# A change to a kernel

A Trainium2 kernel in Tile for eight cores. Each change is traced through the code before it is run; then its result is given, and at the end why.

## The inputs

From the reference program:

~~~python
kernel_name = 'mk_sandwich_d1_jaxref_r8_66b27e'
_drawn_inputs = setup_float32
def setup_float32(seed: int=0):
    np.random.seed(seed)
    _w = jnp.asarray
    def _L0_attn_setup():
        import jax, jax.numpy as jnp
        import numpy as np
        H = 16
        HD = 64
        W = 128
        G = 32
        EPS = 1e-06
        NEG = -1e+30
        key = jax.random.key(0)
        ks = jax.random.split(key, 7)
        B, S, D = (1, 1024, 128)
        inner = H * HD
        s = 0.02
        return {'x': jax.random.normal(ks[0], (B, S, D), jnp.float32), 'norm_w': jnp.ones((D,), jnp.float32), 'w_q': jax.random.normal(ks[1], (D, inner), jnp.float32) * s, 'w_k': jax.random.normal(ks[2], (D, inner), jnp.float32) * s, 'w_v': jax.random.normal(ks[3], (D, inner), jnp.float32) * s, 'w_out': jax.random.normal(ks[4], (inner, D), jnp.float32) * s, 'scorer_w': jax.random.normal(ks[5], (D, 1), jnp.float32) * s, 'scorer_b': jnp.zeros((1,), jnp.float32)}
    _L0_attn_in = _L0_attn_setup()
    def _L0_ffn_setup():
        import jax, jax.numpy as jnp
        import numpy as np
        NUM_EXPERTS = 8
        CAPACITY = 80
        key = jax.random.key(0)
        ks = jax.random.split(key, 5)
        D, E, F = (128, NUM_EXPERTS, 512)
        inputs = jax.random.normal(ks[0], (2, 256, D), dtype=jnp.float32)
        gate_w = jax.random.normal(ks[1], (D, E), dtype=jnp.float32) * 0.02
        gate_b = jnp.zeros((E,), dtype=jnp.float32)
        w1 = jax.random.normal(ks[2], (E, D, F), dtype=jnp.float32) * 0.02
        b1 = jnp.zeros((E, F), dtype=jnp.float32)
        w2 = jax.random.normal(ks[3], (E, F, D), dtype=jnp.float32) * 0.02
        b2 = jnp.zeros((E, D), dtype=jnp.float32)
        return {'inputs': inputs, 'gate_w': gate_w, 'gate_b': gate_b, 'w1': w1, 'b1': b1, 'w2': w2, 'b2': b2}
    _L0_ffn_in = _L0_ffn_setup()
    _d = {'L0_attn_x': _L0_attn_in['x'], 'L0_attn_norm_w': _L0_attn_in['norm_w'], 'L0_attn_w_q': _L0_attn_in['w_q'], 'L0_attn_w_k': _L0_attn_in['w_k'], 'L0_attn_w_v': _L0_attn_in['w_v'], 'L0_attn_w_out': _L0_attn_in['w_out'], 'L0_attn_scorer_w': _L0_attn_in['scorer_w'], 'L0_attn_scorer_b': _L0_attn_in['scorer_b'], 'L0_ffn_gate_w': _L0_ffn_in['gate_w'], 'L0_ffn_gate_b': _L0_ffn_in['gate_b'], 'L0_ffn_w1': _L0_ffn_in['w1'], 'L0_ffn_b1': _L0_ffn_in['b1'], 'L0_ffn_w2': _L0_ffn_in['w2'], 'L0_ffn_b2': _L0_ffn_in['b2']}
    _x0 = _d['L0_attn_x']
    _d['L0_attn_x'] = jax.random.normal(jax.random.fold_in(jax.random.key(0), 1), (1, 2048, 128), dtype=_x0.dtype)
    del _x0
    return _d
def setup_float32(seed=0):
    import zlib
    import numpy as np
    out = dict(_drawn_inputs(seed))
    spreads = {'L0_attn_norm_w': (1.0, 0.2),
     'L0_ffn_gate_b': (0.0, 0.1),
     'L0_ffn_b1': (0.0, 0.1),
     'L0_ffn_b2': (0.0, 0.1)}
    factors = {'L0_attn_w_q': 3.087, 'L0_attn_w_k': 3.775}
    for name, (base, spread) in spreads.items():
        noise = np.random.default_rng([zlib.crc32(name.encode()), seed]).standard_normal(out[name].shape)
        drawn = base * np.exp(spread * noise) if base else spread * noise
        out[name] = jnp.asarray(drawn.astype(out[name].dtype))
    for name, factor in factors.items():
        out[name] = (out[name] * factor).astype(out[name].dtype)
    return out
def setup_inputs():
    return {k: jnp.asarray(v).astype(jnp.bfloat16) for k, v in setup_float32(0).items()}
~~~

## The kernel

This version passes the check below.

~~~python
import concourse.bass as bass
from concourse import mybir
F32 = mybir.dt.float32
F16 = mybir.dt.float16
BF = mybir.dt.bfloat16
I32 = mybir.dt.int32
ALU = mybir.AluOpType
ACTF = mybir.ActivationFunctionType
AX = mybir.AxisListType
GROUPS = [list(range(8))]
NEG = -1.0e30
TINY = 1.1754943508222875e-38
def input_shard_spec():
    return {"L0_attn_x": (None, ("core_a", "core_b", "hbm"), None)}
def kernel(tc, ins, outs):
    nc = tc.nc
    v, s, g, pe, sp = nc.vector, nc.scalar, nc.gpsimd, nc.tensor, nc.sync
    x = ins["L0_attn_x"][0]
    out = outs[0]
    with tc.sbuf_pool(name="sb", bufs=1) as sb, \
         tc.psum_pool(name="pa", bufs=3) as pa, \
         tc.psum_pool(name="pb", bufs=2) as pb, \
         tc.manual_schedule(engines={mybir.EngineType.PE, mybir.EngineType.Activation, mybir.EngineType.DVE}):
        def T(shape, dt, name):
            return sb.tile(shape, dt, name=name)
        def PA(shape, dt=F32):
            return pa.tile(shape, dt, name="A", tag="A")
        def PB(shape, dt=F32):
            return pb.tile(shape, dt, name="B", tag="B")
        def mm(o_, l_, r_, start, stop=True):
            return pe.matmul(o_, lhsT=l_, rhs=r_, start=start, stop=stop, skip_group_check=True)
        xp = T([128, 2, 128], BF, "xp")
        sp.dma_start(out=xp[:], in_=x.rearrange("(p t) d -> p t d", t=2))
        nwc = T([128, 1], BF, "nwc")
        nwr = T([128, 128], BF, "nwr")
        swr = T([128, 128], BF, "swr")
        s.dma_start(out=nwr[:], in_=ins["L0_attn_norm_w"][:].unsqueeze(0).to_broadcast([128, 128]))
        sp.dma_start(out=swr[:], in_=ins["L0_attn_scorer_w"][:, :].rearrange("d o -> o d").to_broadcast([128, 128]))
        s.dma_start(out=nwc[:], in_=ins["L0_attn_norm_w"][:].unsqueeze(1))
        s.preload_act_table_set("natural_log_exp_and_others")
        gw = T([128, 8], BF, "gw")
        sp.dma_start(out=gw[:], in_=ins["L0_ffn_gate_w"][:, :])
        wk = T([128, 1024], BF, "wk")
        wq = T([128, 1024], BF, "wq")
        wv = T([128, 1024], BF, "wv")
        sp.dma_start(out=wk[:], in_=ins["L0_attn_w_k"][:, :])
        s.dma_start(out=wq[:], in_=ins["L0_attn_w_q"][:, :])
        sp.dma_start(out=wv[:], in_=ins["L0_attn_w_v"][:, :])
        gbr = T([128, 8], BF, "gbr")
        wob = T([128, 8, 128], BF, "wob")
        sp.dma_start(out=wob[:], in_=ins["L0_attn_w_out"][:, :].rearrange("(c p) d -> p c d", p=128))
        sp.dma_start(out=gbr[:], in_=ins["L0_ffn_gate_b"][:].unsqueeze(0).to_broadcast([128, 8]))
        b1 = T([128, 512], BF, "b1")
        b2 = T([80, 8, 128], BF, "b2")
        w1 = T([128, 8, 512], BF, "w1")
        w2 = T([128, 8, 4, 128], BF, "w2")
        eps5 = T([128, 1], F32, "eps5")
        g.memset(eps5[:], 1e-5)
        eps11 = T([128, 1], F32, "eps11")
        g.memset(eps11[:], 1e-11)
        warm_r = T([128, 512], F16, "warm_r")
        v.memset(warm_r[:], 0.0)
        one32 = T([128, 128], F32, "one32")
        v.memset(one32[:], 1.0)
        negt = T([128, 256], F32, "negt")
        v.memset(negt[:], -TINY)
        oneh = T([128, 128], F16, "oneh")
        v.memset(oneh[:], 1.0)
        oneb = T([128, 128], BF, "oneb")
        g.memset(oneb[:], 1.0)
        cand = T([16, 2, 66], F32, "cand")
        v.memset(cand[:], 0.0)
        kgbd = T([128, 8, 64], F16, "kgbd")
        v.memset(kgbd[:], 0.0)
        vg = T([128, 4, 65], F16, "vg")
        id32 = T([128, 128], F32, "id32")
        g.affine_select(out=id32[:], in_=one32[:], compare_op=ALU.is_equal, fill=0.0, base=0,
                        pattern=[[1, 128]], channel_multiplier=-1)
        idb = T([128, 128], BF, "idb")
        g.tensor_copy(out=idb[:], in_=id32[:])
        idh = T([128, 128], F16, "idh")
        g.tensor_copy(out=idh[:], in_=id32[:])
        tie = T([128, 2, 256], F32, "tie")
        for t in range(2):
            g.affine_select(out=tie[:, t], in_=negt[:], compare_op=ALU.is_gt, fill=0.0, base=t,
                            pattern=[[-1, 2], [-2, 128]], channel_multiplier=2)
        bias2 = T([128, 1], F32, "bias2")
        g.memset(bias2[:], 2.0)
        def iota32(shape, pattern, base, cm, name, dt=F32):
            t = T(shape, I32, name + "_i")
            g.iota(t[:], pattern=pattern, base=base, channel_multiplier=cm)
            f = T(shape, dt, name)
            g.tensor_copy(out=f[:], in_=t[:])
            return f
        z16 = T([128, 2, 129], F16, "z16")
        li_ = T([128, 2], I32, "li_")
        g.iota(li_[:], pattern=[[1, 2]], base=0, channel_multiplier=2)
        g.tensor_copy(out=z16[:, :, 128], in_=li_[:])
        slot4 = iota32([128, 4, 32], [[0, 4], [1, 32]], 0, 0, "slot4")
        pid_i = T([1, 1], I32, "pid_i")
        wp = PA([128, 512])
        for _ in range(8):
            mm(wp[:], warm_r[:, 0:128], warm_r[:], True)
        def rsqrt(dst, src, scale, bias, name):
            ln = T([128, 2], F32, name)
            s.activation(out=ln[:], in_=src, func=ACTF.Ln, scale=scale, bias=bias)
            s.activation(out=dst, in_=ln[:], func=ACTF.Exp, scale=-0.5)
            return ln
        def stats(src, name):
            st = T([128, 2, 6], F32, name + "_st")
            mv = T([128, 2, 2], F32, name + "_mv")
            for t in range(2):
                v.bn_stats(out=st[:, t], in_=src[:, t])
            for t in range(2):
                v.bn_aggr(out=mv[:, t], in_=st[:, t])
            return mv
        xTp = PA([128, 256], BF)
        for t in range(2):
            pe.transpose(xTp[:, t * 128:(t + 1) * 128], in_=xp[:, t], identity=idb[:])
        mvx = stats(xp, "xp")
        rz = T([128, 2], F32, "rz")
        rsqrt(rz[:], mvx[:, :, 1], 1.0 + 1e-6, eps11[:, 0:1], "lnz")
        rx = T([128, 2], F32, "rx")
        rsqrt(rx[:], mvx[:, :, 1], 1.0, eps5[:, 0:1], "lnrx")
        ws = T([128, 128], F32, "ws")
        v.tensor_tensor(out=ws[:], in0=nwr[:], in1=swr[:], op=ALU.mult)
        nmr = T([128, 2], F32, "nmr")
        jk = [T([128, 256], F32, "jk0"), T([128, 256], F32, "jk1")]
        dot = T([128, 2], F32, "dot")
        for t in range(2):
            v.scalar_tensor_tensor(out=jk[t][:, 0:128], in0=xp[:, t], scalar=mvx[:, t, 0:1], in1=ws[:], op0=ALU.subtract,
                                   op1=ALU.mult, accum_out=dot[:, t:t + 1])
            if t == 0:
                v.scalar_tensor_tensor(out=nmr[:], in0=mvx[:, :, 0], scalar=-1.0, in1=rz[:], op0=ALU.mult, op1=ALU.mult)
        sc = T([128, 2], F32, "sc")
        v.tensor_tensor(out=sc[:], in0=dot[:], in1=rz[:], op=ALU.mult)
        for t in range(2):
            s.activation(out=z16[:, t, 0:128], in_=xp[:, t], func=ACTF.Identity, scale=rz[:, t:t + 1], bias=nmr[:, t:t + 1])
        nw32 = T([128, 1], F32, "nw32")
        v.tensor_copy(out=nw32[:], in_=nwc[:])
        rp1 = PB([128, 256])
        for t in range(2):
            pe.transpose(rp1[:, t * 128:(t + 1) * 128], in_=sc[:, t:t + 1].to_broadcast([128, 128]), identity=id32[:])
        hTp = PB([128, 256], F16)
        for t in range(2):
            pe.transpose(hTp[:, t * 128:(t + 1) * 128], in_=z16[:, t, 0:128], identity=idh[:])
        hT = T([128, 256], F16, "hT")
        gw32 = T([128, 8], F32, "gw32")
        g.tensor_copy(out=gw32[:], in_=gw[:])
        s.activation(out=hT[:].rearrange("d (p t) -> d t p", t=2), in_=hTp[:].rearrange("d (t p) -> d t p", t=2),
                     func=ACTF.Copy, scale=nw32[:, 0:1])
        xT = T([128, 256], BF, "xT")
        s.copy(out=xT[:], in_=xTp[:])
        def ranks(rp, col, name):
            rk = T([128, 2], F32, name)
            for b in range(2):
                rk_i = v.scalar_tensor_tensor(out=jk[b][:].rearrange("p (t q) -> p t q", t=2), in0=rp, scalar=col(b),
                                              in1=tie[:, b].rearrange("p (t q) -> p t q", t=2), op0=ALU.subtract,
                                              op1=ALU.is_gt, accum_out=rk[:, b:b + 1])
            ranks.last = rk_i
            return rk
        pid = g.partition_id()
        g.store(pid_i[0:1, 0:1], pid)
        for _ in range(2):
            mm(wp[:], warm_r[:, 0:128], warm_r[:], True)
        rk1 = ranks(rp1[:].rearrange("p (t q) -> p t q", t=2), lambda b: sc[:, b:b + 1], "rk1")
        oh1 = T([128, 2, 32], F16, "oh1")
        v.tensor_tensor(out=oh1[:], in0=slot4[:, 0].unsqueeze(1).to_broadcast([128, 2, 32]), in1=rk1[:].unsqueeze(2).to_broadcast([128, 2, 32]), op=ALU.is_equal)
        oh1s = T([128, 2, 32], F32, "oh1s")
        v.tensor_tensor(out=oh1s[:], in0=slot4[:, 0].unsqueeze(1).to_broadcast([128, 2, 32]), in1=rk1[:].unsqueeze(2).to_broadcast([128, 2, 32]), op=ALU.is_equal)
        kT = T([128, 8, 256], F16, "kT")
        qT = T([128, 8, 256], F16, "qT")
        va = T([128, 2, 16, 65], F16, "va")
        g.memset(va[:, :, :, 64:65], 1.0)
        zero32 = T([128, 128], F32, "zero32")
        g.memset(zero32[:], 0.0)
        cmask = T([128, 128], BF, "cmask")
        g.affine_select(out=cmask[:], in_=zero32[:], compare_op=ALU.is_ge, fill=NEG,
                        base=0, pattern=[[1, 128]], channel_multiplier=-1)
        cm4 = cmask[:].unsqueeze(1).to_broadcast([128, 4, 128])
        PT = T([128, 2, 2, 2, 512], F16, "PT")
        def project(wt, dst, c4, *evac):
            p = PA([128, 4, 256])
            for c in range(4):
                cc_ = c4 * 4 + c
                mm(p[:, c], wt[:, cc_ * 128:(cc_ + 1) * 128], hT[:], c % 2 == 0)
            n_ = 4 // len(evac)
            es_ = [f(out=dst[:, c4 * 4 + n_ * i:c4 * 4 + n_ * i + n_], in_=p[:, n_ * i:n_ * i + n_]) for i, f in enumerate(evac)]
            if len(es_) == 2:
                tc.declare_no_dep(es_[1].ins, es_[0].ins, reason="separate banks")
        sps = {}
        def score_mm(hf, w):
            p = PA([128, 2, 512])
            sps[hf, w] = p
            for par in range(2):
                mm(p[:, par].rearrange("p (c q) -> p c q", c=4), idb[:], cm4, True, False)
            for c in range(4):
                cc_ = hf * 4 + c
                for par in range(2):
                    sl = slice(64 * par, 64 * par + 64)
                    mm(p[:, par, c * 128:(c + 1) * 128], kT[sl, cc_, w * 128:(w + 1) * 128],
                       qT[sl, cc_, w * 128:(w + 1) * 128], False)
        def score_exp(hf, w):
            s.activation(out=PT[:, w, hf], in_=sps[hf, w][:], func=ACTF.Exp, scale=0.125, bias=bias2[:, 0:1])
        vps = {}
        def value_mm(w):
            p = PA([128, 1024])
            vps[w] = p
            for c in range(2):
                mm(p[:, c * 512:(c + 1) * 512], hT[:, w * 128:(w + 1) * 128], wv[:, c * 512:(c + 1) * 512], True)
        def value_evac(w, c0, c1, evac):
            evac(out=va[:, w, c0:c1, 0:64], in_=vps[w][:].rearrange("p (h d) -> p h d", h=16)[:, c0:c1])
        project(wk, kT, 0, s.copy)
        project(wq, qT, 0, v.tensor_copy, s.copy)
        cpt = PB([128, 512])
        cp = cpt[0:16, 0:260].rearrange("p (b f) -> p b f", b=2)
        n = 0
        for b in range(2):
            for t in range(2):
                mm(cp[:, b, 0:129], oh1[:, t].rearrange("p (s b) -> p b s", b=2)[:, b], z16[:, t], n == 0, t == 1)
                n += 1
        for b in range(2):
            for t in range(2):
                mm(cp[:, b, 129:130], oh1s[:, t].rearrange("p (s b) -> p b s", b=2)[:, b], sc[:, t:t + 1], False, t == 1)
        for t in range(2):
            mm(cpt[:, 320:352], sc[:, t:t + 1].to_broadcast([128, 128]), oh1s[:, t], False, t == 1)
        gpp = PB([128, 3, 8])
        mm(gpp[:, 2], oneb[:], gw[:], True)
        for t in range(2):
            mm(gpp[:, t], xT[:, t * 128:(t + 1) * 128], gw[:], False)
        v.tensor_copy(out=cand[:].bitcast(F16)[:, :, 0:129], in_=cp[:, :, 0:129])
        v.tensor_copy(out=cand[:, :, 65:66], in_=cp[:, :, 129:130])
        candr = T([128, 32], F32, "candr")
        v.tensor_copy(out=candr[:], in_=cpt[:, 320:352])
        evs = T([128, 2, 66], F32, "evs")
        evr = T([128, 8, 32], F32, "evr")
        with tc.collective(replica_groups=GROUPS, shared_outs=[evs[:], evr[:]], sems=1) as cc:
            (recv,) = cc.sems
            inc = cc.remote_dma_broadcast_einops(evs[:].rearrange("p a b -> p (a b)"), cand[:].rearrange("p a b -> p (a b)"),
                                                 remote_sem=recv, repeat="R p f -> S (R p) f")
            inc += cc.remote_dma_broadcast_einops(evr[:], candr[:], remote_sem=recv, repeat="R p f -> S p R f")
            trig = [i for i in nc.cur_bb.bb.instructions if i.engine == mybir.EngineType.Pool][-1]
            cc.wait_inc(recv, inc, acquire=[evs[:], evr[:]])
        sg = T([128, 8], F32, "sg")
        v.tensor_copy(out=sg[:], in_=gpp[:, 2])
        nX8 = T([128, 2, 8], F32, "nX8")
        for t in range(2):
            v.scalar_tensor_tensor(out=nX8[:, t], in0=sg[:], scalar=mvx[:, t, 0:1], in1=gpp[:, t], op0=ALU.mult, op1=ALU.subtract)
        pid_f = T([1, 1], F32, "pid_f")
        v.tensor_copy(out=pid_f[:], in_=pid_i[:])
        project(wk, kT, 1, v.tensor_copy)
        project(wq, qT, 1, s.copy)
        score_mm(0, 0)
        score_exp(0, 0)
        pidp = PB([128, 1])
        mm(pidp[:], one32[0:1, :], pid_f[:], True)
        own = T([128, 1], F32, "own")
        v.tensor_copy(out=own[:], in_=pidp[:])
        with tc.issue_after(trig):
            pc_i = T([128, 1], I32, "pc_i")
            g.iota(pc_i[:], pattern=[[0, 1]], base=0, channel_multiplier=1)
            sb_i = T([128, 1], I32, "sb_i")
            v.tensor_scalar(out=sb_i[:], in0=pc_i[:], scalar1=4, scalar2=8, op0=ALU.arith_shift_right, op1=ALU.arith_shift_left)
            sb_f = T([128, 1], F32, "sb_f")
            v.tensor_copy(out=sb_f[:], in_=sb_i[:])
            rel = T([128, 1], F32, "rel")
            v.scalar_tensor_tensor(out=rel[:], in0=own[:], scalar=-256.0, in1=sb_f[:], op0=ALU.mult, op1=ALU.add)
            posq = iota32([128, 256], [[1, 256]], 0, 0, "posq")
            g.memset(vg[:, :, 64:65], 1.0)
            ev = evs[:].bitcast(F16)
            rows = evr[:].rearrange("p r (q b) -> p b (r q)", b=2)
            rk2 = ranks(rows, lambda b: evs[:, b, 65:66], "rk2")
            rank2_i = ranks.last
            score_mm(0, 1)
            score_exp(0, 1)
            value_mm(0)
            oh2 = T([128, 2, 4, 32], F16, "oh2")
            v.tensor_tensor(out=oh2[:].rearrange("p b j k -> p b (j k)"),
                            in0=slot4[:].rearrange("p j k -> p (j k)").unsqueeze(1).to_broadcast([128, 2, 128]),
                            in1=rk2[:].unsqueeze(2).to_broadcast([128, 2, 128]), op=ALU.is_equal)
            gi = T([128, 2], F16, "gi")
            v.tensor_scalar(out=gi[:], in0=ev[:, :, 128], scalar1=rel[:, 0:1], scalar2=None, op0=ALU.add)
            score_mm(1, 0)
            score_exp(1, 0)
            hgp = PB([128, 33])
            for b in range(2):
                mm(hgp[:, 0:32], ev[:, b, 0:128], oh2[:, b, 0], b == 0, b == 1)
            for b in range(2):
                mm(hgp[:, 32:33], oh2[:, b].rearrange("p j k -> p (j k)"), gi[:, b:b + 1], False, b == 1)
            value_evac(0, 0, 4, v.tensor_copy)
            score_mm(1, 1)
            score_exp(1, 1)
            hg = T([128, 32], F16, "hg")
            v.tensor_scalar(out=hg[:], in0=hgp[:, 0:32], scalar1=nw32[:, 0:1], scalar2=None, op0=ALU.mult)
            gic = T([128, 1], F32, "gic")
            v.tensor_copy(out=gic[:], in_=hgp[:, 32:33])
            gmask = T([128, 256], BF, "gmask")
            v.tensor_scalar(out=gmask[:], in0=posq[:], scalar1=gic[:, 0:1], scalar2=NEG, op0=ALU.is_lt, op1=ALU.mult)
            value_evac(0, 4, 8, v.tensor_copy)
            kgp = PB([128, 8, 32])
            for c in range(8):
                mm(kgp[:, c], wk[:, c * 128:(c + 1) * 128], hg[:], c == 0)
            vgp = PB([128, 4, 64])
            wv4 = wv[:].rearrange("p (a g b d) -> p a b g d", a=2, g=4, b=2)
            for j in range(4):
                mm(vgp[32 * j:32 * j + 32], hg[:], wv4[:, j // 2, j % 2], True)
            v.tensor_copy(out=kgbd[0:64, :, 0:32], in_=kgp[0:64])
            v.tensor_copy(out=kgbd[64:128, :, 32:64], in_=kgp[64:128])
            PG = T([128, 4, 256], F16, "PG")
            gm2 = gmask[:].unsqueeze(1).to_broadcast([128, 2, 256])
            pgp = PA([128, 4, 256])
            for hf in range(2):
                mm(pgp[:, 2 * hf:2 * hf + 2], idb[:], gm2, True, False)
            for gg in range(4):
                for k in range(2):
                    mm(pgp[64 * k:64 * k + 64, gg], kgbd[:, gg + 4 * k], qT[:, gg + 4 * k], False)
            for w in range(2):
                sl = slice(w * 128, w * 128 + 128)
                s.activation(out=PG[:, :, sl], in_=pgp[:, :, sl], func=ACTF.Exp, scale=0.125, bias=bias2[:, 0:1])
            v.tensor_copy(out=vg[:, :, 0:64], in_=vgp[:])
            value_evac(0, 8, 16, v.tensor_copy)
            value_mm(1)
            value_evac(1, 0, 16, s.copy)
            o16 = T([128, 2, 1024], F16, "o16")
            rl = T([128, 2, 4, 4], F32, "rl")
            oT = T([128, 8, 256], F16, "oT")
            pvt = {}
            pva = {}
            def pv_local(hf, w):
                if (hf, w) == (1, 0):
                    pvt[hf, w] = [PB([128, 260]), PB([128, 260])]
                else:
                    p = pva[hf, w] = PA([128, 2, 512])
                    pvt[hf, w] = [p[:, 0], p[:, 1]]
                for k in range(2):
                    for gg in range(4):
                        mm(pvt[hf, w][k][:, gg * 65:gg * 65 + 65], PT[:, w, hf, k, gg * 128:gg * 128 + 128], va[:, w, 8 * hf + 2 * gg + k], gg == 0, False)
            def pv_global(hf, w):
                for gg in range(4):
                    for k in range(2):
                        j = 2 * hf + k
                        sl = slice(32 * j, 32 * j + 32)
                        mm(pvt[hf, w][k][:, gg * 65:gg * 65 + 65], PG[sl, gg, w * 128:(w + 1) * 128], vg[sl, gg], False)
            def parts(hf, w):
                o_ = o16[:, w, hf * 512:(hf + 1) * 512].rearrange("p (g k d) -> p k g d", g=4, k=2)
                r_ = rl[:, w, hf * 2:hf * 2 + 2]
                if (hf, w) == (1, 0):
                    for k in range(2):
                        yield pvt[hf, w][k][:].rearrange("p (g d) -> p g d", g=4), r_[:, k], o_[:, k]
                else:
                    pv = pva[hf, w][:, :, 0:260].rearrange("p k (g d) -> p k g d", g=4)
                    yield pv, r_, o_
            def recip(hf, w):
                for pv, r_, o_ in parts(hf, w):
                    v.reciprocal(out=r_, in_=pv[..., 64])
            def normalise(hf, w):
                for pv, r_, o_ in parts(hf, w):
                    v.tensor_tensor(out=o_, in0=pv[..., 0:64], in1=r_.unsqueeze(len(r_.shape)).to_broadcast(list(o_.shape)), op=ALU.mult)
            def flip(hf, w, evac):
                if len(evac) == 2:
                    tp = PA([128, 2, 1024], F16)[:, :, 0:256].rearrange("p a (c q) -> p a c q", c=2)
                    for c in range(4):
                        cc_ = hf * 4 + c
                        pe.transpose(tp[:, c // 2, c % 2], in_=o16[:, w, cc_ * 128:(cc_ + 1) * 128], identity=idh[:])
                    es_ = [f(out=oT[:, hf * 4 + 2 * i:hf * 4 + 2 * i + 2, w * 128:(w + 1) * 128], in_=tp[:, i]) for i, f in enumerate(evac)]
                    tc.declare_no_dep(es_[1].ins, es_[0].ins, reason="separate banks")
                    return
                tp = (PA if (hf, w) == (0, 0) else PB)([128, 4, 128], F16)
                for c in range(4):
                    cc_ = hf * 4 + c
                    pe.transpose(tp[:, c], in_=o16[:, w, cc_ * 128:(cc_ + 1) * 128], identity=idh[:])
                evac[0](out=oT[:, hf * 4:hf * 4 + 4, w * 128:(w + 1) * 128], in_=tp[:])
            xc = T([128, 2, 128], F32, "xc")
            for t in range(2):
                g.tensor_scalar(out=xc[:, t], in0=xp[:, t], scalar1=mvx[:, t, 0:1], scalar2=None, op0=ALU.subtract)
            lnx = T([128, 2, 128], F32, "lnx")
            for t in range(2):
                g.tensor_scalar(out=lnx[:, t], in0=xc[:, t], scalar1=rx[:, t:t + 1], scalar2=None, op0=ALU.mult)
            vxe = T([128, 2], F32, "vxe")
            v.tensor_scalar(out=vxe[:], in0=mvx[:, :, 1], scalar1=1.0 + 1e-5, scalar2=None, op0=ALU.add)
            pv_local(0, 0)
            pv_local(1, 0)
            pv_global(0, 0)
            pv_global(1, 0)
            recip(0, 0)
            recip(1, 0)
            normalise(0, 0)
            normalise(1, 0)
            oT2 = oT[:].rearrange("p c (q t) -> p c t q", t=2)
            def project_out(hf):
                for t in range(2):
                    for c in range(4 * hf, 4 * hf + 4):
                        mm(a[:, t], oT2[:, c, t], wob[:, c], False, c == 7)
            pv_local(0, 1)
            pv_global(0, 1)
            recip(0, 1)
            normalise(0, 1)
            flip(0, 0, [s.copy])
            pv_local(1, 1)
            pv_global(1, 1)
            recip(1, 1)
            normalise(1, 1)
            flip(1, 0, [s.copy])
            a_ = PA([128, 2, 512])
            a = a_[:, :, 0:128]
            for t in range(2):
                mm(a[:, t], id32[:], lnx[:, t], True, False)
            flip(0, 1, [s.copy])
            flip(1, 1, [s.copy, v.tensor_copy])
            project_out(0)
            project_out(1)
            ew = T([128, 8], F32, "ew")
            for e in range(8):
                g.memset(ew[:, e:e + 1], 2.0 ** -e)
            triI = T([128, 128], F16, "triI")
            g.affine_select(out=triI[:], in_=oneh[:], compare_op=ALU.is_ge, fill=0.0,
                            base=0, pattern=[[1, 128]], channel_multiplier=-1)
            triS = T([128, 128], F16, "triS")
            g.affine_select(out=triS[:], in_=oneh[:], compare_op=ALU.is_gt, fill=0.0,
                            base=0, pattern=[[1, 128]], channel_multiplier=-1)
            eoff = T([128, 2, 8], F16, "eoff")
            eo_i = T([128, 2, 8], I32, "eo_i")
            g.iota(eo_i[:], pattern=[[0, 2], [256, 8]], base=-1, channel_multiplier=0)
            eo_f = T([128, 2, 8], F32, "eo_f")
            g.tensor_copy(out=eo_f[:], in_=eo_i[:])
            g.tensor_scalar(out=eoff[:], in0=eo_f[:], scalar1=1.0 / 128.0, scalar2=None, op0=ALU.mult)
            cslot = iota32([128, 8, 80], [[256, 8], [1, 80]], 0, 0, "cslot", F16)
            prow = iota32([128, 8], [[256, 8]], 0, 1, "prow")
            e256 = iota32([128, 8], [[256, 8]], 0, 0, "e256")
            rid = iota32([128, 8, 8], [[1, 8], [0, 8]], 0, 0, "rid")
            rlow = T([128, 8, 8], F32, "rlow")
            g.tensor_scalar(out=rlow[:], in0=rid[:], scalar1=own[:, 0:1], scalar2=None, op0=ALU.is_lt)
            g.memset(b1[:], 0.0)
            sp.dma_start(out=b2[:], in_=ins["L0_ffn_b2"][:, :].unsqueeze(0).to_broadcast([80, 8, 128]))
            sp.dma_start(out=b1[0:8], in_=ins["L0_ffn_b1"][:, :])
            after = mybir.DependencyInfo(mybir.DependencyClass.Sync, mybir.DependencyReason.DATA)
            for h in range(4):
                ld = sp.dma_start(out=w1[:, 2 * h:2 * h + 2], in_=ins["L0_ffn_w1"][2 * h:2 * h + 2].rearrange("e d f -> d e f"))
                tc.add_manual_dep(ld.ins, rank2_i.ins.name, after, reason="leave the queues to the exchange")
            for h in range(4):
                ld = sp.dma_start(out=w2[:, 2 * h:2 * h + 2], in_=ins["L0_ffn_w2"][2 * h:2 * h + 2].rearrange("e (p c) d -> p e c d", c=4))
                tc.add_manual_dep(ld.ins, rank2_i.ins.name, after, reason="leave the queues to the exchange")
            selx = T([128, 640], F16, "selx")
            sely = T([128, 640], F16, "sely")
            g.memset(selx[:], 1.0)
            g.affine_select(out=sely[:], in_=selx[:], compare_op=ALU.is_ge, fill=0.0, base=0,
                            pattern=[[1, 640]], channel_multiplier=-80)
            g.affine_select(out=selx[:], in_=sely[:], compare_op=ALU.is_ge, fill=0.0, base=79,
                            pattern=[[-1, 640]], channel_multiplier=80)
        as_ = T([128, 2, 128], F32, "as_")
        sta = T([128, 2, 6], F32, "sta")
        mva = T([128, 2, 2], F32, "mva")
        c1_ = s.copy(out=as_[:, 1], in_=a[:, 1])
        b0_ = v.bn_stats(out=sta[:, 0], in_=a[:, 0])
        c0_ = s.copy(out=as_[:, 0], in_=a[:, 0])
        b1_ = v.bn_stats(out=sta[:, 1], in_=a[:, 1])
        tc.declare_no_dep(b0_.ins, c1_.ins, reason="separate banks")
        tc.declare_no_dep(b1_.ins, c0_.ins, reason="separate banks")
        for t in range(2):
            v.bn_aggr(out=mva[:, t], in_=sta[:, t])
        wp = PB([128, 512])
        for k in range(1):
            mm(wp[:], warm_r[:, 0:128], warm_r[:], True)
        aTp = PB([128, 256])
        for t in (1, 0):
            pe.transpose(aTp[:, t * 128:(t + 1) * 128], in_=as_[:, t], identity=id32[:])
        aT = T([128, 256], F32, "aT")
        s.copy(out=aT[:], in_=aTp[:])
        ra = T([128, 2], F32, "ra")
        lna = rsqrt(ra[:], mva[:, :, 1], 1.0, eps5[:, 0:1], "lna")
        ra2 = T([128, 2], F32, "ra2")
        s.activation(out=ra2[:], in_=lna[:], func=ACTF.Exp, scale=-1.0)
        gap = PB([128, 2, 8])
        for t in range(2):
            mm(gap[:, t], aT[:, t * 128:(t + 1) * 128], gw32[:], t == 0)
        c2 = T([128, 2], F32, "c2")
        for t in range(2):
            v.scalar_tensor_tensor(out=jk[t][:, 0:128], in0=a[:, t], scalar=2.0 / 128.0, in1=xc[:, t], op0=ALU.mult, op1=ALU.mult,
                                   accum_out=c2[:, t:t + 1])
        v1 = T([128, 2], F32, "v1")
        v2 = T([128, 2], F32, "v2")
        v.scalar_tensor_tensor(out=v2[:], in0=ra2[:], scalar=-1e-5, in1=vxe[:], op0=ALU.mult, op1=ALU.add)
        v.tensor_tensor(out=v1[:], in0=c2[:], in1=ra[:], op=ALU.mult)
        v.tensor_tensor(out=v1[:], in0=v1[:], in1=v2[:], op=ALU.add)
        r1 = T([128, 2], F32, "r1")
        rsqrt(r1[:], v1[:], 1.0, 0.0, "lnr")
        s.preload_act_table_set("gelu_apprx_tanh_and_others")
        ng = T([128, 2, 8], F32, "ng")
        nL = T([128, 2, 8], F32, "nL")
        for t in range(2):
            v.scalar_tensor_tensor(out=ng[:, t], in0=sg[:], scalar=mva[:, t, 0:1], in1=gap[:, t], op0=ALU.mult, op1=ALU.subtract)
        for t in range(2):
            v.scalar_tensor_tensor(out=nL[:, t], in0=ng[:, t], scalar=ra[:, t:t + 1], in1=nX8[:, t], op0=ALU.mult, op1=ALU.add)
        u = T([128, 2, 128], F32, "u")
        nb = T([128, 2], F32, "nb")
        nbr = T([128, 2], F32, "nbr")
        nlg = T([128, 2, 8], F32, "nlg")
        def u_(t):
            v.scalar_tensor_tensor(out=u[:, t], in0=a[:, t], scalar=ra[:, t:t + 1], in1=xc[:, t], op0=ALU.mult, op1=ALU.add)
        v.scalar_tensor_tensor(out=nb[:], in0=mva[:, :, 0], scalar=-1.0, in1=ra[:], op0=ALU.mult, op1=ALU.mult)
        for t in range(2):
            v.scalar_tensor_tensor(out=nlg[:, t], in0=nL[:, t], scalar=r1[:, t:t + 1], in1=gbr[:], op0=ALU.mult, op1=ALU.subtract)
        v.tensor_tensor(out=nbr[:], in0=nb[:], in1=r1[:], op=ALU.mult)
        u_(0)
        mn = T([128, 2], F32, "mn")
        v.tensor_reduce(out=mn[:], in_=nlg[:], axis=AX.X, op=ALU.min)
        eqw = T([128, 2, 8], F32, "eqw")
        e2 = T([128, 2], F32, "e2")
        for t in range(2):
            v.scalar_tensor_tensor(out=eqw[:, t], in0=nlg[:, t], scalar=mn[:, t:t + 1], in1=ew[:], op0=ALU.is_equal, op1=ALU.mult,
                                   accum_out=e2[:, t:t + 1])
        m1 = T([128, 2, 8], F16, "m1")
        for t in range(2):
            v.tensor_scalar(out=m1[:, t], in0=eqw[:, t], scalar1=2.0, scalar2=e2[:, t:t + 1], op0=ALU.mult, op1=ALU.is_gt)
        u_(1)
        t16 = T([128, 2, 128], F16, "t16")
        for t in range(2):
            s.activation(out=t16[:, t], in_=u[:, t], func=ACTF.Identity, scale=r1[:, t:t + 1], bias=nbr[:, t:t + 1])
        w1v = w1[:].rearrange("p e (f c) -> p e c f", c=4)
        b1v = b1[:].rearrange("p (f c) -> p c f", c=4)
        hh = T([128, 4, 4, 160], F16, "hh")
        yb = T([128, 8, 128], F16, "yb")
        hps = [None] * 4
        def bias1(u_):
            hps[u_] = PA([128, 2, 512])
            for c in range(4):
                mm(hps[u_][:, c // 2, (c % 2) * 160:(c % 2) * 160 + 160], b1v[:, c], selx[:, u_ * 160:(u_ + 1) * 160], c % 2 == 0, False)
        def ffn1(u_):
            for c in range(4):
                for k in range(2):
                    e = 2 * u_ + k
                    o0 = (c % 2) * 160 + k * 80
                    mm(hps[u_][:, c // 2, o0:o0 + 80], w1v[:, e, c], xd[:, e * 80:(e + 1) * 80], False)
            s.activation(out=hh[:, u_].rearrange("p (a b) n -> p a (b n)", a=2), in_=hps[u_][:, :, 0:320], func=ACTF.Gelu_apprx_tanh)
        def ffn2(u_):
            y2 = (PB if u_ == 0 else PA)([128, 2, 128])
            for k in range(2):
                e = 2 * u_ + k
                for c in range(4):
                    mm(y2[0:80, k], hh[:, u_, c, k * 80:(k + 1) * 80], w2[:, e, c], k == 0 and c == 0, c == 3)
            e0 = 2 * u_
            v.tensor_tensor(out=yb[0:80, e0:e0 + 2], in0=y2[0:80], in1=b2[:, e0:e0 + 2], op=ALU.add)
        bias1(0)
        bias1(1)
        for k in range(5):
            mm(wp[:], warm_r[:, 0:128], warm_r[:], True)
        cum = PB([128, 2, 8])
        mm(cum[:], oneh[:], eoff[:], True, False)
        mm(cum[:, 0], triI[:], m1[:, 0], False, False)
        mm(cum[:, 1], triI[:], m1[:, 0], False, False)
        mm(cum[:, 0], triS[:], m1[:, 1], False)
        mm(cum[:, 1], triI[:], m1[:, 1], False)
        cnt = PB([128, 8])
        for t in range(2):
            mm(cnt[:], oneh[:], m1[:, t], t == 0, t == 1)
        slot = T([128, 2], F32, "slot")
        for t in range(2):
            v.scalar_tensor_tensor(out=jk[t][:, 0:8], in0=cum[:, t], scalar=1.0, in1=m1[:, t], op0=ALU.mult, op1=ALU.mult,
                                   accum_out=slot[:, t:t + 1])
        oh = T([128, 2, 640], F16, "oh")
        cs_ = cslot[:].rearrange("p e j -> p (e j)")
        xd = T([128, 640], F16, "xd")
        for hf in range(2):
            for t in range(2):
                sl = slice(hf * 320, hf * 320 + 320)
                v.tensor_scalar(out=oh[:, t, sl], in0=cs_[:, sl], scalar1=slot[:, t:t + 1], scalar2=None, op0=ALU.is_equal)
        cnts = T([128, 8], F32, "cnts")
        v.tensor_copy(out=cnts[:], in_=cnt[:])
        for hf in range(2):
            xdp = PB([128, 320])
            for t in range(2):
                mm(xdp[:], t16[:, t], oh[:, t, hf * 320:(hf + 1) * 320], t == 0, t == 1)
            if hf:
                v.tensor_copy(out=xd[:, 320:640], in_=xdp[:])
            else:
                s.copy(out=xd[:, 0:320], in_=xdp[:])
        call = T([128, 8, 8], F32, "call")
        with tc.collective(replica_groups=GROUPS, shared_outs=[call[:]], sems=1) as cc:
            (recv,) = cc.sems
            inc = cc.remote_dma_broadcast_einops(call[:], cnts[:], remote_sem=recv, repeat="R p f -> S p R f")
            trig2 = [i for i in nc.cur_bb.bb.instructions if i.engine == mybir.EngineType.Pool][-1]
            cc.wait_inc(recv, inc, acquire=[call[:]])
        ffn1(0)
        ffn1(1)
        srp = PB([128, 256])
        for t in range(2):
            pe.transpose(srp[:, t * 128:(t + 1) * 128], in_=slot[:, t:t + 1].to_broadcast([128, 128]), identity=id32[:])
        srow = T([128, 256], F16, "srow")
        v.tensor_copy(out=srow[:], in_=srp[:])
        bias1(2)
        ffn1(2)
        cb = T([128, 8, 256], F16, "cb")
        with tc.issue_after(trig2):
            x1 = T([128, 2, 128], F32, "x1")
            for t in range(2):
                g.tensor_scalar(out=x1[:, t], in0=u[:, t], scalar1=nb[:, t:t + 1], scalar2=mvx[:, t, 0:1], op0=ALU.add, op1=ALU.add)
            for e in range(8):
                eng = g if e in (6, 7) else v
                eng.tensor_scalar(out=cb[0:80, e], in0=srow[0:80], scalar1=prow[0:80, e:e + 1], scalar2=None, op0=ALU.is_equal)
        bias1(3)
        ffn1(3)
        s.preload_act_table_set("natural_log_exp_and_others")
        d = T([128, 2, 8], F32, "d")
        v.tensor_tensor(out=d[:], in0=nlg[:], in1=mn[:].unsqueeze(2).to_broadcast([128, 2, 8]), op=ALU.subtract)
        ex = T([128, 2, 8], F32, "ex")
        s.activation(out=ex[:], in_=d[:], func=ACTF.Exp, scale=-1.0)
        ffn2(0)
        ffn2(1)
        cl = T([128, 8, 8], F32, "cl")
        v.tensor_tensor(out=cl[:], in0=call[:], in1=rlow[:], op=ALU.mult)
        off = T([128, 8], F32, "off")
        v.tensor_reduce(out=off[:], in_=cl[:].rearrange("p r e -> p e r"), axis=AX.X, op=ALU.add)
        ffn2(2)
        yp = PB([128, 2, 128])
        def combine(es_):
            for e in es_:
                for t in range(2):
                    mm(yp[:, t], cb[0:80, e, t * 128:(t + 1) * 128], yb[0:80, e], t == 0 and e == 0, e == 7)
        ffn2(3)
        combine(range(2))
        combine(range(2, 8))
        v.tensor_tensor(out=off[:], in0=off[:], in1=e256[:], op=ALU.subtract)
        gps = T([128, 2], F32, "gps")
        for t in range(2):
            v.scalar_tensor_tensor(out=jk[t][:, 0:8], in0=off[:], scalar=slot[:, t:t + 1], in1=m1[:, t], op0=ALU.add, op1=ALU.mult,
                                   accum_out=gps[:, t:t + 1])
        es = T([128, 2], F32, "es")
        v.tensor_reduce(out=es[:], in_=ex[:], axis=AX.X, op=ALU.add)
        epsg = T([128, 2], F32, "epsg")
        v.scalar_tensor_tensor(out=epsg[:], in0=es[:], scalar=1e-5, in1=es[:], op0=ALU.mult, op1=ALU.mult)
        keep = T([128, 2], F32, "keep")
        v.tensor_scalar(out=keep[:], in0=gps[:], scalar1=79.5, scalar2=None, op0=ALU.is_lt)
        mvy = stats(yp, "y")
        lny = T([128, 2], F32, "lny")
        for t in range(2):
            s.activation(out=lny[:, t:t + 1], in_=mvy[:, t, 1:2], func=ACTF.Ln, scale=1.0, bias=epsg[:, t:t + 1])
        ry = T([128, 2], F32, "ry")
        s.activation(out=ry[:], in_=lny[:], func=ACTF.Exp, scale=-0.5)
        yc = T([128, 2, 128], F32, "yc")
        ob = T([128, 2, 128], BF, "ob")
        for t in range(2):
            v.tensor_scalar(out=yc[:, t], in0=yp[:, t], scalar1=mvy[:, t, 0:1], scalar2=keep[:, t:t + 1],
                            op0=ALU.subtract, op1=ALU.mult)
        for t in range(2):
            v.scalar_tensor_tensor(out=ob[:, t], in0=yc[:, t], scalar=ry[:, t:t + 1], in1=x1[:, t], op0=ALU.mult, op1=ALU.add)
        oall = T([128, 8, 256], BF, "oall")
        with tc.collective(replica_groups=GROUPS, shared_outs=[oall[:]], sems=1) as cc:
            (recv,) = cc.sems
            inc = cc.remote_dma_broadcast_einops(oall[:], ob[:].rearrange("p t d -> p (t d)"), remote_sem=recv, repeat="R p f -> S p R f")
            cc.wait_inc(recv, inc, acquire=[oall[:]])
        sp.dma_start(out=out[0].rearrange("(r p t) d -> p r (t d)", r=8, t=2), in_=oall[:])
~~~

## The check

Each version is built for the chip and then run in the instruction-level simulator with its race detector on. The run must end, and the outputs must be finite and agree with the reference within bounds. A version can fail by a data race, a semaphore race, a deadlock, NaN or inf, wrong values, a read of memory that it has not written, or a refusal by the build. The simulator fills memory that was never written with NaN and refuses most reads of bytes that still belong to an earlier tile. Tile gives a tile its slot at its first write; tiles of one tag take their slots in the order in which the code first writes them, while other ready work may be reordered; a deadlock over slots is found when the kernel is built.

## Change 1, to the kernel above

~~~diff
--- before.py
+++ after.py
@@ -9,6 +9,8 @@
 AX = mybir.AxisListType
 GROUPS = [list(range(8))]
 NEG = -1.0e30
+RL_LO = 1.0e4
+RL_HI = 1.0 / 0.05
 TINY = 1.1754943508222875e-38
 def input_shard_spec():
     return {"L0_attn_x": (None, ("core_a", "core_b", "hbm"), None)}
@@ -406,9 +408,83 @@
             for t in range(2):
                 mm(a[:, t], id32[:], lnx[:, t], True, False)
             flip(0, 1, [s.copy])
+            okc = T([128, 2], F32, "okc")
+            rlf = rl[:].rearrange("p w k g -> p (w k g)")
+            v.scalar_tensor_tensor(out=jk[0][:, 0:32], in0=rlf, scalar=RL_LO, in1=rlf, op0=ALU.max, op1=ALU.is_equal,
+                                   accum_out=okc[:, 0:1])
+            v.scalar_tensor_tensor(out=jk[1][:, 0:32], in0=rlf, scalar=RL_HI, in1=rlf, op0=ALU.min, op1=ALU.is_equal,
+                                   accum_out=okc[:, 1:2])
             flip(1, 1, [s.copy, v.tensor_copy])
+            okp = PB([128, 1])
+            for k in range(2):
+                mm(okp[0:1], okc[:, k:k + 1], one32[:, 0:1], k == 0, k == 1)
+            bad = T([1, 1], I32, "bad")
+            v.tensor_scalar(out=bad[:], in0=okp[0:1], scalar1=-1.0, scalar2=float(2 * 128 * 32), op0=ALU.mult, op1=ALU.add)
             project_out(0)
             project_out(1)
+            engs = (mybir.EngineType.PE, mybir.EngineType.Activation, mybir.EngineType.DVE)
+            unsafe = nc.values_load(bad[0:1, 0:1], engines=engs, min_val=0, max_val=2 * 128 * 32,
+                                    skip_runtime_bounds_check_because="a count of at most 2 * 128 * 32")
+            nmx = T([128, 2], F32, "nmx")
+            sm = T([128, 4], F32, "sm")
+            sms = T([128, 2], F32, "sms")
+            mq = T([128, 160], F32, "mq")
+            sS = T([128, 2, 160], F32, "sS")
+            kcat = T([128, 8, 160], F16, "kcat")
+            p16 = T([128, 2, 128], F16, "p16")
+            g16 = T([128, 128], F16, "g16")
+            pT = T([128, 3, 128], F16, "pT")
+            def shifted(w):
+                ws_ = slice(w * 128, w * 128 + 128)
+                v.memset(g16[:], 0.0)
+                v.tensor_copy(out=kcat[:, :, 0:128], in_=kT[:, :, ws_])
+                for k in range(2):
+                    sl = slice(64 * k, 64 * k + 64)
+                    v.tensor_copy(out=kcat[sl, :, 128:160], in_=kgbd[sl, :, 32 * k:32 * k + 32])
+                mp = PB([128, 160])
+                mm(mp[:, 0:128], cmask[:], idb[:], True)
+                mm(mp[:, 128:160], gmask[:, ws_], idb[:, 0:32], False)
+                s.copy(out=mq[:], in_=mp[:])
+                for c in range(8):
+                    sp_ = PA([128, 2, 512])
+                    for k in range(2):
+                        sl = slice(64 * k, 64 * k + 64)
+                        mm(sp_[:, k, 0:160], qT[sl, c, ws_], kcat[sl, c], True)
+                    v.tensor_tensor(out=sS[:], in0=sp_[:, :, 0:160], in1=mq[:].unsqueeze(1).to_broadcast([128, 2, 160]), op=ALU.add)
+                    v.tensor_reduce(out=nmx[:], in_=sS[:], axis=AX.X, op=ALU.max)
+                    v.tensor_scalar(out=nmx[:], in0=nmx[:], scalar1=-0.125, scalar2=None, op0=ALU.mult)
+                    for k in range(2):
+                        s.activation(out=p16[:, k], in_=sS[:, k, 0:128], func=ACTF.Exp, scale=0.125, bias=nmx[:, k:k + 1],
+                                     accum_out=sm[:, k:k + 1])
+                        g0 = 64 * (c // 4) + 32 * k
+                        s.activation(out=g16[:, g0:g0 + 32], in_=sS[:, k, 128:160], func=ACTF.Exp, scale=0.125, bias=nmx[:, k:k + 1],
+                                     accum_out=sm[:, 2 + k:3 + k])
+                    v.tensor_tensor(out=sms[:], in0=sm[:, 0:2], in1=sm[:, 2:4], op=ALU.add)
+                    v.reciprocal(out=sms[:], in_=sms[:])
+                    tp = PB([128, 3, 128], F16)
+                    for k in range(2):
+                        pe.transpose(tp[:, k], in_=p16[:, k], identity=idh[:])
+                    pe.transpose(tp[:, 2], in_=g16[:], identity=idh[:])
+                    s.copy(out=pT[:], in_=tp[:])
+                    for k in range(2):
+                        j = 2 * (c // 4) + k
+                        js = slice(32 * j, 32 * j + 32)
+                        op_ = PB([128, 64])
+                        mm(op_[:], pT[:, k], va[:, w, 2 * c + k, 0:64], True, False)
+                        mm(op_[:], pT[js, 2], vg[js, c % 4, 0:64], False)
+                        v.tensor_scalar(out=o16[:, w, c * 128 + k * 64:c * 128 + k * 64 + 64], in0=op_[:],
+                                        scalar1=sms[:, k:k + 1], scalar2=None, op0=ALU.mult)
+            with tc.If(unsafe != 0, preferred_fallthrough_block=False):
+                shifted(0)
+            with tc.If(unsafe != 0, preferred_fallthrough_block=False):
+                shifted(1)
+                for w in range(2):
+                    for hf in range(2):
+                        flip(hf, w, [s.copy])
+                for t in range(2):
+                    mm(a[:, t], id32[:], lnx[:, t], True, False)
+                project_out(0)
+                project_out(1)
             ew = T([128, 8], F32, "ew")
             for e in range(8):
                 g.memset(ew[:, e:e + 1], 2.0 ** -e)
~~~

### Trace

1. The diff, hunk by hunk.
 - Constants: `RL_LO = 1.0e4`, `RL_HI = 1.0 / 0.05` = 20.
 - After `flip(0, 1, ...)`: SBUF `okc` [128,2]; reads of `rl`; scratch `jk[0]`, `jk[1]`.
 - After `flip(1, 1, ...)`: PSUM `okp` (tag B), SBUF `bad` I32 [1,1].
 - After `project_out(1)`: `values_load` of `bad` on PE, Activation and DVE; SBUF tiles `nmx, sm, sms, mq, sS, kcat, p16, g16, pT`; function `shifted(w)`, with PSUM tiles `mp`, `tp`, `op_` (tag B) and `sp_` (tag A).
 - Two `tc.If(unsafe != 0)` blocks: `shifted(0)`; then `shifted(1)`, four flips, and both halves of `a` redone.

2. Are the bytes of `rl` written? `recip` fills `rl[:, w, hf*2:hf*2+2]` for (0,0), (1,0), (0,1), (1,1), which is all 32 floats per partition. All four precede the new reads in DVE code order. `jk` is F32 [128,256], and its earlier use in `ranks` is finished; its later use for `c2` rewrites it.

3. What value does the guard take? The first line tests `max(rl, 1e4) == rl`, true only for rl >= 10000. The second tests `min(rl, 20) == rl`, true only for rl <= 20. No number satisfies both, so each element adds at most 1. `okp` is therefore at most 128*32 = 4096, and `bad` = 8192 - okp is at least 4096. The branch is taken on every core, and its arithmetic decides the result. `bad` stays in 0..8192, as declared.

4. Operands of the guard. `okc` columns are F32 [128,1] stationary, and `one32[:, 0:1]` is F32 moving, filled by `v.memset`. The output is [1,1], starting at k==0. The counts are small integers, exact in FP32. DVE reads one PSUM operand and writes I32 in SBUF. The register exists on the three engines that work inside the blocks: only `v`, `s` and `pe` appear there.

5. Masks in `shifted`. `cmask[key, q]` is 0 for q >= key. `mm(mp[:, 0:128], cmask[:], idb[:], True)` gives mp[q, key], the needed transpose. The second product uses start False in columns 128..159. By the Trainium skill's PSUM page the first start cleared the bits of the whole bank, so these columns overwrite. `gmask[32j+k, q]` is the same for every j because `oh2` repeats the slots over j; `idb[:, 0:32]` picks rows 0..31, giving mp[q, 128+n] for global n. Both operands are BF, and -1e30 times 0 stays finite.

6. Scores, c=0, k=0: lhsT `qT[0:64, 0, ws_]`, rhs `kcat[0:64, 0]` (160 columns), output [query, key] in bank 0 of `sp_`; k=1 uses partitions 64..127 and bank 1. `kcat[:, :, 0:128]` comes from `kT`. Columns 128..159 come from `kgbd[0:64, :, 0:32]` and `kgbd[64:128, :, 32:64]`, exactly the two blocks written from `kgp`. Middle c=4 and last c=7 only change the chunk index. No column of `kcat` is left unwritten.

7. Softmax. `sS` adds `mq`; the maximum is over 160 keys, and each query keeps its own local key, so it is finite. `nmx` becomes -0.125*max, so exponents are at most 0 and masked terms become 0. `sm` columns 0,1 hold local sums and columns 2,3 global sums, all F32; `sms` is positive. Does an ACT accumulator carry over between instructions? Each call names its own `accum_out`; the Trainium skill describes the accumulator output as the sum of results along the free dimension. The page does not spell out the reset between calls, so a small doubt remains.

8. Values. For c=0, k=1: g0=32, j=1, js=32..63. For c=4, k=0: g0=64, j=2, js=64..95. For c=7, k=1: g0=96, j=3, js=96..127. After transposing `g16`, `pT[js, 2]` holds that head's global probabilities. `vg[js, c % 4]` was formed with `wv4[:, j // 2, j % 2]`, so its head is 8*(c//4) + 2*(c%4) + k = 2c+k, the same head as `va[:, w, 2 * c + k]`. `g16` is zeroed first, so the early transposes read no unwritten bytes. The `o16` target c*128 + k*64 matches the `(g k d)` layout in `parts`.

9. Can two row tiles meet in the bank of `op_`? The first matmul uses 128 rows, the second 32 rows from 32j, into one bank. The TensorE page states that MATMULs start and complete in program order, but the PSUM page warns of different row tiles of one tiling mode. Here a full-array matmul comes first and occupies every row group; only one small row tile follows before the tile is read.

10. Slots. Does the long-lived `a_` starve tag A? `a_` keeps one of three slots while 16 `sp_` tiles pass. Strict rotation would return to its slot and block. The tail answers this: `wp`, `aTp`, `gap` share two B slots, `wp` is used again after `gap`, and `gap` can start only in the slot `aTp` frees. Slots therefore come from what is free, and two A slots remain. Each `sp_` is released by the `tensor_tensor`. Tag B: `mp` ends at `s.copy`; `tp` at `pT`; each `op_` at its scaling. PE, ACT and DVE code order never puts a reader behind a later tile's writer. `okp` ends at `bad`. No cycle appears.

11. Rewriting `a`. The first block writes only `o16[:, 0]`, the second `o16[:, 1]`; then four flips cover `oT` fully. `mm(a[:, t], id32[:], lnx[:, t], True, False)` starts again in bank t, one bank for each t, so the earlier unshifted sum is overwritten, not added to. `project_out(0)` and `(1)` complete it. Later readers `c1_`, `b0_`, `c0_`, `b1_` come after the block.

12. Other matters. `Exp` and copy remain under the already loaded set. New SBUF is about 6 KiB per partition, small. In the new lines PE matmul operand pairs are F16/F16, BF/BF or F32/F32, with F16/BF only in the existing `project_out`. Edges such as `rank2_i` and `trig` now cross conditional blocks; the printed lines do not show the builder's handling, and no line forbids it. No collective lies inside a block, and every core takes it.

13. Weighing. The odd thresholds force the slow path but do not make it wrong; it computes the same normalised attention with a maximum shift. The riskiest new access is the restart of `a` after the earlier projection, closed by `True` in `mm(a[:, t], id32[:], lnx[:, t], True, False)`. Residual doubt lies in conditional-block handling and the ACT accumulator. The forecast is a pass.

Verdict before the run: it passes the check (chance of passing: 72 in 100).

### Result

The version deadlocked.

~~~text
concourse.bass_interp.DeadlockException: Deadlock detected!
Tile A_593 (needed by I-584, BassTileConditionalBlock from kernel.py::477) is waiting for a slot of tag 'A' (without tag= or offset=, a tile's tag is its name) of pool 'pa' (bufs=3); only 1 of that tag's slots is held (by A_530), but this control-flow block can't start until as many are free as its body uses.
If the tiles on a line above must be live at the same time, raise bufs= for their tag or give some of them another tag.
Core 0, ins I-793, BassTileConditionalBlock from kernel.py::479 deadlocked waiting for instruction I-683, InstMatmult from kernel.py::467 to complete in instruction I-793
Core 0, ins I-793, BassTileConditionalBlock from kernel.py::479 deadlocked waiting for instruction I-746, InstTensorTensor from kernel.py::453 to complete in instruction I-793
Core 0, ins I-793, BassTileConditionalBlock from kernel.py::479 deadlocked waiting for instruction I-595, InstMatmult from kernel.py::33 to complete in instruction I-793
Core 0, ins I-793, BassTileConditionalBlock from kernel.py::479 deadlocked waiting for instruction I-658, InstMatmult from kernel.py::467 to complete in instruction I-793
Core 0, ins I-793, BassTileConditionalBlock from kernel.py::479 deadlocked waiting for instruction I-721, InstTensorTensor from kernel.py::453 to complete in instruction I-793
Core 0, ins I-793, BassTileConditionalBlock from kernel.py::479 deadlocked waiting for instruction I-784, InstTensorCopy from kernel.py::468 to complete in instruction I-793
Core 0, ins I-793, BassTileConditionalBlock 
~~~

## Trying a fix

The message names A_593, needed by the conditional block of line 477, likely `shifted(0)`. Tag 'A' has 3 slots, one held by A_530, and the block cannot start until as many are free as its body uses. A_530 is likely `a_`, written by the `id32` matmuls before the block and read after both. `sp_ = PA([128, 2, 512])` stands inside `for c in range(8)`, so eight tiles rotate through all 3 slots: 3 needed, 2 free, for ever. The printed list of line 479 waiters is cut. A repair must leave `a_` its slot. Two pools fill the eight PSUM banks (3*2 + 2*1), so more buffers do not fit. One `sp_` per call needs 1 slot in the first block; the second needs 2 with the A tile of `flip(0, 0, ...)`.

~~~diff
--- before.py
+++ after.py
@@ -446,6 +446,6 @@
                 mm(mp[:, 128:160], gmask[:, ws_], idb[:, 0:32], False)
                 s.copy(out=mq[:], in_=mp[:])
+                sp_ = PA([128, 2, 512])
                 for c in range(8):
-                    sp_ = PA([128, 2, 512])
                     for k in range(2):
                         sl = slice(64 * k, 64 * k + 64)
~~~

The blocks then ask for at most 1 and 2 A slots beside `a_`, which fits 3. Both B slots are free at each block, since `okp` ends at `bad`. Reusing `sp_` makes each chunk's matmuls wait for the preceding `tensor_tensor`, an ordering Tile tracks, and each bank keeps its row tile. What remains is a second fault hidden by the deadlock: SBUF tiles shared by two blocks, or the values of the always-taken path. Chance of passing: 77 in 100.

The patched version passed the check.

The pass confirms that one `sp_` per call lets both blocks start; the patched version was not run on a chip. It cures the fault for the check. That the second block needs two slots was not tested alone. The bounds remain to mend: nothing is both at least 1.0e4 and at most 20, so the shortcut was never tried.

## Why change 1 failed

The rule that decides is in the message: a control-flow block starts only when as many slots are free as its body uses. That fits how Tile treats an `If`, as one discrete unit. The releases inside the body come too late to count. Before the change these lines held no `If`, so each tile of tag A waited only for one slot that an earlier tile gave back, and a long-lived `a_` did no harm.

On a chip. The build stops while the instructions are being ordered, so no program exists and nothing reaches a chip.

The trace in hindsight. Step 10 went wrong. It named `a_` as the holder of one slot and counted 16 `sp_` tiles, then took "two A slots remain" as enough, as if each `sp_` could take a slot when an earlier one was released, and ended with "No cycle appears". The count of two is right; that two suffice is false here. The tail's use of `wp`, `aTp` and `gap`, cited as proof, lies outside any `If` and shows nothing about a block's start.

The printed code had the numbers; the reservation rule is taken from the message. Step 10 also passed over the second block's `flip(hf, w, [s.copy])`, which takes one more `PA` tile at (0, 0).

Step 12 saw that conditional blocks might be handled differently but tied this only to `rank2_i` and `trig`, not to slots. Step 13 then ranked the restart of `a` as the riskiest access and forecast a pass, although the build never got past the slots. Step 3's finding holds: the guard always selects the fallback. The patched version, which still takes it, passed with values within the bounds.

To carry over. When a change moves pool tiles into a `tc.If` body, compare the slots the whole body uses per tag, beside those of tiles already live before it, with `bufs` minus the tiles live across the block. Release inside the body does not help the block to start.
